# A change to a kernel

A Trainium2 kernel in raw Bass. Each change is traced through the code before it is run; then its result is given, and at the end why.

## The inputs

From the reference program:

~~~python
kernel_name = 'mk_adj_preln_d4_adj_512_2d96b9'
~~~

The reference program's inputs, by name, type and shape:

~~~text
x: float32 [3327, 512]
adj: int32 [3327, 3327]
L0_gnn_W_self: float32 [512, 512]
L0_gnn_b_self: float32 [512]
L0_gnn_W_nb: float32 [512, 512]
L0_gnn_b_nb: float32 [512]
L0_gnn_W_comb: float32 [1024, 512]
L0_gnn_b_comb: float32 [512]
L1_gnn_W: float32 [8, 512, 64]
L1_gnn_a: float32 [8, 128]
L2_gnn_W: float32 [4, 128, 128]
L2_gnn_a: float32 [4, 256]
L3_gnn_W: float32 [512, 512]
L3_gnn_a1: float32 [512]
L3_gnn_a2: float32 [512]
~~~

## The kernel

This version passes the check below. Parts that the changes do not touch are left out, as marked.

~~~python
import concourse.bass as bass
from concourse import mybir
from contextlib import ExitStack
N, D, P = 3327, 512, 128
NT = 26
LAST = N - (NT - 1) * P
NEG = -9000000000000000.0
HEADS = [1, 8, 4, 1]
FP32 = mybir.dt.float32
I32 = mybir.dt.int32
BF16 = mybir.dt.bfloat16
FP16 = mybir.dt.float16
U32 = mybir.dt.uint32
ALU = mybir.AluOpType
ACT = mybir.ActivationFunctionType
AX = mybir.AxisListType
NK = 16
LROW = 20
NSEG = 5
SEG = 666
PART = SEG + 8
HALF = 256
ROW = 2 * HALF + 8
WIDE = 2 * HALF + 16
LOW = -1e30
GUESS = float(0x5F3759DF - (1 << 30) - (1 << 22))
TILES_WITH = [26, 25, 21, 16, 11, 7, 4, 2, 1, 1, 1, 1, 1, 1, 1]
SLOTS = [sum(t < n for n in TILES_WITH) for t in range(NT)]
TOTAL = sum(SLOTS)
ORDER = [24, 23, 22] + [t for pair in zip([1, 2, 3, 0, 4, 5, 6, 7, 8, 9], [21, 20, 19, 18, 17, 16, 15, 14, 13, 12]) for t in pair] + [10, 11, 25]
FIRST = [sum(SLOTS[t] for t in ORDER[:s]) for s in range(NT + 1)]
NS = 32
FIRST_XV = 10
NX = 5
PAIRS = {1: 0, 2: 0, 3: 0, 4: 1, 5: 1, 6: 2, 7: 2, 8: 2, 15: 4}
def units(l, t):
    pairs = PAIRS[SLOTS[t]] if l == 1 else 0
    return [(2 * k, 2) for k in range(pairs)] + [(k, 1) for k in range(2 * pairs, SLOTS[t])]
def units_ahead(l, s):
    return sum(len(units(i, t)) for i in range(1, l + 1) for t in (ORDER if i < l else ORDER[:s]))
class Signals(dict):
    def __init__(self, nc, ctx, prefix):
        super().__init__()
        self.nc, self.ctx, self.prefix = nc, ctx, prefix
    def __missing__(self, name):
        self[name] = self.ctx.enter_context(self.nc.semaphore(self.prefix + name))
        return self[name]
class Steps:
    def __init__(self, e, sem):
        self.e, self.sem, self.n = e, sem, 0
    def __call__(self, instruction):
        instruction.then_inc(self.sem, 1)
        self.n += 1
    def wait(self):
        if self.n:
            self.e.wait_ge(self.sem, self.n)
def rows(t):
    return min(P, N - t * P)
def pieces(t):
    return [(0, P)] if t < NT - 1 else [(0, 112), (112, LAST)]
def places():
    base, before, held, at = {}, {}, [None] * NS, 0
    for l in range(4):
        for s, t in enumerate(ORDER):
            if at + SLOTS[t] > NS:
                at = 0
            base[l, s] = at
            for k in range(SLOTS[t]):
                before[l, s, k] = held[at]
                held[at] = (l, s, k)
                at += 1
    return base, before
def dense(nc, ctx, g, dr):
    f, WE, st, ident = g["f"], g["WE"], g["small"], g["ident"]
    S = Signals(nc, ctx, "n_")
    ps, ps2 = g["psum"][:, 0, :], g["psum"][:, 1, :]
    brow, ones = g["brow"], g["ones"]
    hT = f(0, 4 * N).rearrange("p (k n) -> p k n", n=N)
    WH = f(13312, NT * D).rearrange("p (t o) -> p t o", o=D)
    base = 13312 * 2
    DB, U = f(base, N), f(base + 3328, N)
    ADJ = f(base + 6656, N).bitcast(I32)
    V = f(base + 9984, N)
    PT = f(base + 13312, NT * P).rearrange("p (t i) -> p t i", i=P)
    WDB = f(base + 13312, 4 * P).rearrange("p (k i) -> p k i", i=P)
    assert base + 13312 + NT * P <= g["arena_words"]
    XT, YT, VT, H, HT, BI = (f(base + D * k, D) for k in range(6))
    W = f(base + 3328, 4 * D).rearrange("p (k o) -> p k o", k=4)
# ... lines 89 to 91 left out
    def got(e, name):
        e.wait_ge(S[name], 1)
        e.sem_clear(S[name])
    def step(e, name, instruction):
        instruction.then_inc(S[name], 1)
        e.wait_ge(S[name], 1)
        e.sem_clear(S[name])
    def sync(e):
        def at(i):
            return bass.ds(nc.s_assert_within(i * P - ((i + 7) >> 5), 0, N - P, skip_runtime_bounds_check_because="i < 26"), P)
        def move(dst, src, **how):
            e.dma_start(dst, src, **how).then_inc(S["moved"], 16)
            e.wait_ge(S["moved"], 16)
            e.sem_clear(S["moved"])
        def add_rows(l, i):
            move(XT, (dr["x"] if l <= 1 else dr["XS"][l - 2])[at(i), :])
            if l:
                move(YT, dr["Y"][at(i), :])
            if l == 1:
                move(VT, dr["V"][at(i), :])
            e.sem_inc(S["vector_turn"], 1)
            if l:
                got(e, "sync_turn")
                move((dr["out"] if l == 4 else dr["XS"][l - 1])[at(i), :], XT)
                if l < 4:
                    e.sem_inc(S["vector_turn"], 1)
        for l in range(4):
            NH, F = HEADS[l], D // HEADS[l]
            move(W.rearrange("p k o -> p (k o)"), dr["PW"][0 if l == 0 else l + 1])
            if l == 0:
                move(W2.rearrange("p k o -> p (k o)"), dr["PW"][1])
                move(brow[0:1, 0, :], dr["PB"])
                e.sem_inc(S["tensor_turn"], 1)
                got(e, "sync_turn")
# ... lines 126 to 156 left out
    def tensor(e):
        def product(w, n):
            for k in range(4):
                last = e.matmul(ps[:, 0:n], HT[:, k * P:(k + 1) * P], w(k), start=k == 0, stop=k == 3)
            return last
        for l in range(4):
            NH, F = HEADS[l], D // HEADS[l]
            if l == 0:
                got(e, "tensor_turn")
                e.matmul(ps, ones[0:1, :], brow[0:1, 0, :], start=True, stop=True).then_inc(S["vector_turn"], 1)
            with e.Fori(0, NT):
                got(e, "tensor_turn")
# ... lines 169 to 196 left out
    def vector(e):
        def v(instruction):
            step(e, "v_step", instruction)
# ... lines 200 to 215 left out
        for l in range(4):
            NH, F = HEADS[l], D // HEADS[l]
# ... lines 218 to 239 left out
            for h in range(NH):
                if l:
                    got(e, "vector_turn")
                    e.tensor_copy(WDB, WE[:, l - 1, :, h:h + 1].broadcast_to([P, 4, P])).then_inc(S["tensor_turn"], 1)
                    for q, (j, n) in enumerate(columns):
                        got(e, "vector_turn")
# ... lines 246 to 275 left out
    def scalar(e):
        for l in range(4):
            with e.Fori(0, NT):
                if l == 3:
                    got(e, "scalar_turn")
                    e.activation(VT, VT, ACT.Exp).then_inc(S["vector_turn"], 1)
                got(e, "scalar_turn")
                e.activation(H, XT, ACT.Relu, bias=st[:, 9:10], scale=st[:, 8:9]).then_inc(S["tensor_turn"], 1)
            for h in range(HEADS[l] if l else 0):
                with e.Fori(0, NT):
                    got(e, "scalar_turn")
                    e.activation(U, U, ACT.Exp, bias=st[:, 11:12], accum_out=st[:, 10:11]).then_inc(S["vector_turn"], 1)
    return dict(sync=sync, tensor=tensor, vector=vector, scalar=scalar)
def edges(nc, ctx, g, dr):
    f, psum = g["f"], g["psum"]
    ident, WE = g["ident"], g["WE"]
    S = Signals(nc, ctx, "s_")
    g["flag_set"] = S["flag"]
    at = [0]
    def take(n, shape=None, dt=None):
        v = f(at[0], n)
        at[0] += n
        if dt is not None:
            v = v.bitcast(dt)
        return v if shape is None else v.rearrange(shape[0], **shape[1])
    by_tile = lambda n: ("p (t c) -> p t c", dict(t=NT))
    X = take(NT * D, ("p (t o) -> p t o", dict(o=D)))
    WLF = [take(4 * WIDE) for _ in range(2)]
    W0 = [w[:, 0:4 * D].rearrange("p (k o) -> p k o", k=4) for w in WLF]
    WL = [w.rearrange("p (k a o) -> p k a o", k=4, a=2) for w in WLF]
    R = take(NT * LROW, by_tile(LROW))
    lists_at = at[0]
    LR = take(NT * LROW, by_tile(LROW))
    IDX, IDP, NID = take(NT * NK, by_tile(NK), U32), take(NT * NK, by_tile(NK), U32), take(NT, None, U32)
    EMPTY = take(NT * NK, by_tile(NK))
    assert at[0] - lists_at >= NSEG * PART // 2
    MARK = [f(lists_at, NSEG * PART // 2).bitcast(FP16)]
    SM = take(2 * NT * 8, ("p (a t h) -> p a t h", dict(a=2, h=8)))
    COUNT, FOUND, DEG, RDEG, CAP = (take(NT) for _ in range(5))
    HS = take(4 * NT, ("p (k t) -> p k t", dict(k=4)))
    B3, ones16 = take(HALF, None, BF16), take(P // 2, None, BF16)
    UPPER = take(P)
    NCL = NK + 1
    CLASS = take(NCL)
    KIND, AHEAD, ONES = take(NCL * NT), take(NCL * NT + 1), take(NCL * NT)
    RANK, RANK8 = take(NT), take(NT * 8, ("p (t c) -> p t c", dict(c=8)))
    RANKI, TILEI, TILEF, ADDR = take(NT, None, I32), take(NT, None, I32), take(NT), take(NT, None, U32)
    PICK, COLUMN, CAND2, tmp16 = take(NSEG * 8, None, U32), take(NSEG * 8), take(NSEG * 8), take(NK)
    START, EIGHT = take(NSEG), take(4, None, FP16)
    ST6, MV = take(NT * 6, ("p (t c) -> p t c", dict(c=6))), take(NT * 2, ("p (t c) -> p t c", dict(c=2)))
    RS, NM, HV, TT = take(NT), take(NT), take(NT), take(NT)
    hsum, mrow, fl, LONE = take(4), take(ROW), take(5), take(NT - 1)
    small = [take(20) for _ in range(2)]
    HH = [take(D) for _ in range(2)]
    H = HH[0]
    HT = [take(D, ("p (k i) -> p k i", dict(k=4))) for _ in range(2)]
    WO = [take(WIDE) for _ in range(2)]
    ring = at[0]
    GB = take(NS * WIDE, ("p (n o) -> p n o", dict(o=WIDE)))
    after = at[0]
    at[0] = ring
    S1, S2, PA, PB = (take(4 * D, ("p (k o) -> p k o", dict(k=4))) for _ in range(4))
    MARK += [take(NSEG * PART // 2, None, FP16) for _ in range(2)]
    RAW2 = take(D)
    ADJ = [take(NSEG * SEG)]
    TO = [WO[0][:, 0:D], WO[1][:, 0:D], take(D), take(D)]
    PARTS = [v[0:1, 0:HALF].bitcast(BF16) for v in (KIND, AHEAD, take(HALF))]
    assert at[0] <= after
    at[0] = after
    AB = [f(after + D * n, D) for n in range(6)]
    ADJ = [take(NSEG * SEG), take(NSEG * SEG), ADJ[0]]
    assert at[0] <= g["arena_words"], at[0]
    at[0] = after
    XV = [take(2 * D) for _ in range(NX)]
    E = [take(NK * 8) for _ in range(2)]
    most, rden = take(8), take(8)
    Y = [take(D) for _ in range(2)]
# ... lines 353 to 358 left out
    p_wh, p_sc = psum[:, 6:8, 0:HALF + 8], psum[:, 5, 0:16]
    first = [(1.7, ("turn", 0))] + [(3.5, ("mix", 0, k)) for k in range(4)] + [(3.5, ("bias", 0))]
    second = [(1.7, ("turn", 1))] + [(3.5, ("mix", 1, k)) for k in range(4)] + [(4.4, ("bias", 1))]
    own_work = [(1.95, ("own", t, part)) for t in range(NT) for part in range(2)]
    work = first + own_work[:8] + second + own_work[8:]
    total, spent = sum(w for w, _ in work), 0.0
    JOBS = [[] for _ in range(NT + 1)]
    for w, job in work:
        spent += w
        JOBS[next(t for t in range(NT + 1) if t == NT or spent <= total * (t + 1) / 26)].append(job)
    JOBS[18].append(("turn", 3))
    BANKS = [("turn", 0), ("mix", 0), ("turn", 1), ("mix", 1), ("turn", 3)]
    GROUPS = [(0, 5), (5, 13), (13, NT)]
    NORMS = {2: 0, 4: 1, 10: 2}
    BASE, BEFORE = places()
    XV_AFTER = [max(s, FIRST_XV + (s + 1) // 2) for s in range(NT)]
    STEP_OF_LAST = ORDER.index(NT - 1)
    SETUP = dict(ident=2, xpad=3, mark=9, eight=10, start=11, id=13, upper=15, mrow=20, ones=21, we=22, ones16=23, classes=24, line=25,
                 sm=26, cap=26 + len(set(SLOTS)))
    def bank(kind, which, k):
        return 4 * BANKS.index((kind, which)) + k
    def wait_pieces(e, name, t, n):
        e.wait_ge(S[name + "_0"], 16 * n)
        if t == NT - 1:
            e.wait_ge(S[name + "_1"], 16)
    def start_pieces(e, name, t, dst, src):
        for q, (a, b) in enumerate(pieces(t)):
            e.dma_start(dst(a, b), src(a, b)).then_inc(S[f"{name}_{q}"], 16)
    def wait_gather(e, l, s):
        e.wait_ge(S[f"gather{s % 8}"], 16 * (l * sum(SLOTS[t] for t in ORDER[s % 8::8]) + sum(SLOTS[t] for t in ORDER[s % 8:s + 1:8])))
    def wait_used(e, l, s, k):
        n = FIRST[s] + k + 1
        if l == 0:
            e.wait_ge(S["added"], adds_ahead(s) + max(k, 1))
        elif l < 3:
            e.wait_ge(S["summed"], units_ahead(l, s) + max(i for i, (first, _) in enumerate(units(l, ORDER[s])) if first <= k) + 1)
        else:
            e.wait_ge(S["blended"], n)
    def adds_ahead(s):
        return sum(max(SLOTS[t] - 1, 1) for t in ORDER[:s])
    def wait_num_read(e, l, s):
        if l < 3:
            e.wait_ge(S["x_new"], l * NT + s + 1)
        else:
            e.wait_ge(S["y"], s + 1)
    def ht_of(m, t):
        return HT[m % 2] if m >= NT else X[:, t, :].rearrange("p (k i) -> p k i", k=4)
    def wait_out(e, name, t):
        n = 4 if name == "tout" else 2
        e.wait_ge(S[f"{name}{t % n}_0"], 16 * (t // n + 1))
        if t == NT - 1:
            e.wait_ge(S[f"{name}{t % n}_1"], 16)
    def wait_products(e, m):
        if m < NT:
            e.wait_ge(S["own_self"], m + 1)
        else:
            e.wait_ge(S["proj"], m - NT + 1)
    def wait_stored(e, l, s):
        e.wait_ge(S[f"stored{s % 2}"], 16 * (l * NT // 2 + s // 2 + 1))
        if s == STEP_OF_LAST:
            e.wait_ge(S["stored_end"], 16 * (l + 1))
    def halves(v):
        return v.rearrange("p (a o) -> p a o", a=2)
    def sync(e):
        def load_adj(t):
            if t >= 3:
                e.wait_ge(S["mark"], t - 2)
            if t == NT - 1:
                e.wait_ge(S["adjpad"], 1)
            buf = ADJ[t % 3].bitcast(I32)
            start_pieces(e, f"adj{t % 3}", t, lambda a, b: buf[a:b, 0:N], lambda a, b: dr["adj"][t * P + a:t * P + b, :])
        def load_x(k):
            a, b = GROUPS[k]
            b = min(b, NT - 1)
            e.dma_start(X[:, a:b, :], dr["x"][a * P:b * P, :].rearrange("(t p) o -> p t o", p=P)).then_inc(S[f"x{k}"], 16)
            if k == 2:
                e.wait_ge(S["setup"], SETUP["xpad"])
                t = NT - 1
                start_pieces(e, "xc", t, lambda a, b: X[a:b, t, :], lambda a, b: dr["x"][t * P + a:t * P + b, :])
        def wl(i):
            e.wait_ge(S[("own_nb", "own_self")[i]], NT)
            e.wait_ge(S[f"pw{i}"], 16)
            e.wait_ge(S[f"pw{i + 2}"], 16)
            src = dr["PW"][i + 2].rearrange("p (k a o) -> p k a o", k=4, a=2)
            for a in range(2):
                e.dma_start(WL[i][:, :, a, 0:HALF], src[:, :, a, :]).then_inc(S[f"wl{i}"], 16)
        e.dma_start(g["brow"][0:1, 1, :], dr["b_comb"].rearrange("(a n) -> a n", a=1)).then_inc(S["bcomb"], 16)
        load_adj(0)
        e.dma_start(PA, dr["W_nb"].rearrange("(k p) o -> p k o", p=P)).then_inc(S["pa0"], 16)
        e.dma_start(PB, dr["W_comb"][D:2 * D, :].rearrange("(k p) o -> p k o", p=P)).then_inc(S["pb0"], 16)
        e.dma_start(g["bcol"], dr["b_nb"].rearrange("(k p) -> p k", p=P), allow_slow_non_contiguous=True).then_inc(S["bcol0"], 16)
        load_adj(1)
        load_x(0)
        load_adj(2)
        e.wait_ge(S["setup"], SETUP["mrow"])
        e.dma_start(dr["T"][0][N:N + 1, :], mrow[0:1, :]).then_inc(S["zero"], 16)
        for l, p in enumerate((32, 64, 64, 96)):
            e.dma_start(dr["T"][l][N + 1:N + 2, :], mrow[p:p + 1, :]).then_inc(S["empty_row"], 16)
            if l:
                e.dma_start(dr["T"][l][N:N + 1, :], mrow[0:1, :]).then_inc(S["zero"], 16)
        for t in range(NT + 1):
            if t + 3 < NT:
                load_adj(t + 3)
            if t in (1, 5):
                load_x((t + 3) // 4)
        e.wait_ge(S["mark"], NT - 1)
        for n in range(6):
            l, s = divmod(n, 2)
            l, NH = l + 1, HEADS[l + 1]
            F = D // NH
            if l < 3:
                src = dr[f"a{l}"][:, s * F:(s + 1) * F].rearrange("(q h) o -> q h o", q=1)
            else:
                src = dr[f"a3{s}"].rearrange("(q h o) -> q h o", q=1, h=1)
            e.dma_start(AB[n].rearrange("p (h o) -> p h o", h=NH), src.broadcast_to([P, NH, F])).then_inc(S["ab"], 16)
        for a, b in [(0, (NT - 1) * P)] + [((NT - 1) * P + a, (NT - 1) * P + b) for a, b in pieces(NT - 1)]:
            e.dma_start(dr["XV"][a:b, D:2 * D], dr["x"][a:b, :]).then_inc(S["x_kept"], 16)
        e.wait_ge(S["ranked"], 1)
        for t0, t1, n in ((0, NT - 1, P), (NT - 1, NT, LAST)):
            e.dma_start(dr["T"][0][t0 * P:t0 * P + (t1 - t0 - 1) * P + n, D:ROW].rearrange("(t p) c -> p t c", p=n),
                        RANK8[0:n, t0:t1, :]).then_inc(S["places"], 16)
        e.wait_ge(S["listed"], 16 * NT)
        e.dma_start(LR, dr["LIST"].rearrange("(p t) c -> p t c", t=NT)).then_inc(S["lists_in"], 16)
        wl(0)
        wl(1)
        for l in range(4):
            if l == 1:
                wait_products(e, 2 * NT - 1)
                e.wait_ge(S["mean"], 1)
                e.wait_ge(S["pw4"], 16)
                e.dma_start(WLF[0][:, 0:4 * D], dr["PW"][4]).then_inc(S["w_end"], 16)
            for s, t in enumerate(ORDER if l < 3 else []):
                buf = WO[s % 2]
                e.wait_ge(S["row" if l < 2 else "scored_row"], l * NT + s + 1)
                for q, (a, b) in enumerate(pieces(t)):
                    e.dma_start(dr["T"][l + 1][t * P + a:t * P + b, :], buf[a:b, 0:ROW]).then_inc(S["stored_end" if q else f"stored{s % 2}"], 16)
            if l < 2:
                e.wait_ge(S["mrow"], l + 1)
                e.dma_start(dr["T"][l + 1][N:N + 1, :], mrow[0:1, :]).then_inc(S["mean_out"], 16)
            elif l == 2:
                e.wait_ge(S["hsum"], 3)
                e.dma_start(dr["T"][3][N, 0:D].rearrange("(k p) -> p k", p=P), hsum, allow_slow_non_contiguous=True).then_inc(S["mean_out"], 16)
                e.dma_start(dr["T"][3][N:N + 1, D:ROW], mrow[0:1, HALF:HALF + 8]).then_inc(S["mean_out"], 16)
        for k in range(5):
            e.wait_ge(S[f"pw{k}"], 16)
        e.wait_ge(S["pb_out"], 16)
        e.wait_ge(S["out"], 16 * NT)
    def tensor(e):
        def prep_bank(n, fn):
            if n >= 2:
                e.wait_ge(S["bank_out"], n - 1)
            for c in range(3):
                fn(p_prep[n % 2], c)
            fn(p_prep[n % 2], 3).then_inc(S["bank_in"], 1)
        def turn(which):
            src = PA
            e.wait_ge(S["w3" if which == 3 else f"pa{which}"], 16)
            e.wait_ge(S["setup"], SETUP["ident"])
            for k in range(4):
                prep_bank(bank("turn", which, k),
                          lambda to, c: e.transpose(to[:, c * P:(c + 1) * P], src[:, c, k * P:(k + 1) * P], ident))
        def mix(which, k):
            w = (PB, S2)[which]
            e.wait_ge(S["bank_out"], bank("turn", which, 3) + 1)
            e.wait_ge(S[f"pb{which}"], 16)
            prep_bank(bank("mix", which, k),
                      lambda to, c: e.matmul(to, S1[:, c, k * P:(k + 1) * P], w[:, c, :], start=c == 0, stop=c == 3))
        def bias(which):
            w = (PB, S2)[which]
            e.wait_ge(S[f"bcol{which}"], 16)
            e.wait_ge(S[f"pb{which}"], 16)
            for c in range(4):
                last = e.matmul(p_bias[0:1, :], g["bcol"][:, c:c + 1], w[:, c, :], start=which == 0 and c == 0, stop=False)
            last.then_inc(S["bias_mm"], 1)
            if which:
                e.wait_ge(S["bcomb"], 16)
                e.wait_ge(S["setup"], SETUP["ones"])
                e.matmul(p_bias[0:1, :], g["ones"][0:1, 0:1], g["brow"][0:1, 1, :], start=False, stop=True).then_inc(S["bias_sum"], 1)
        def turn_rows(src, n, m):
            to = p_rows[m % 2] if m < NT else p_t
            if m >= NT:
                e.wait_ge(S["ht"], 4 * m)
            elif m >= 2:
                e.wait_ge(S["ht"], 4 * (m - 1))
            for k in range(4):
                last = e.transpose(to[:, k * P:k * P + n], src[0:n, k * P:(k + 1) * P], ident[0:n, 0:n])
            last.then_inc(S["tr"], 1)
        def node_tr(t, m, src=None):
            e.wait_ge(S["h"], m + 1)
            turn_rows((HH[m % 2] if m < NT else H) if src is None else src, rows(t), m)
        def own(t, part):
            n = rows(t)
            if t == 0 and part == 0:
                node_tr(0, 0)
                node_tr(1, 1)
                e.wait_ge(S["bank_out"], bank("mix", 0, 3) + 1)
            if part == 0:
                e.wait_ge(S["ht"], 4 * (t + 1))
                if t >= 2:
                    e.wait_ge(S["own_row"], t - 1)
            for k in (2 * part, 2 * part + 1):
                last = e.matmul(p_own[t % 2][0:n, :], ht_of(t, t)[:, k, 0:n], W0[0][:, k, :], start=k == 0, stop=k == 3)
            if part:
                last.then_inc(S["own_nb"], 1)
            elif t + 2 < NT:
                node_tr(t + 2, t + 2)
        def own_self(s):
            t = ORDER[s]
            n = rows(t)
            if s == 0:
                e.wait_ge(S["bank_out"], bank("mix", 1, 3) + 1)
                e.wait_ge(S["b3"], 3 * 16)
                e.wait_ge(S["setup"], SETUP["ones16"])
# ... lines 572 to 576 left out
            for k in range(4):
                e.matmul(p_own[s % 2][0:n, :], ht_of(t, t)[:, k, 0:n], W0[1][:, k, :], start=k == 0, stop=False)
            e.matmul(p_own[s % 2][0:n, :], ones16[0:3, 0:n], B3[0:3, :], start=False, stop=True).then_inc(S["own_self"], 1)
        def do(job):
            if job[0] == "turn":
                turn(job[1])
            elif job[0] == "mix":
                mix(job[1], job[2])
            elif job[0] == "bias":
                bias(job[1])
            else:
                own(job[1], job[2])
        for t in range(NT + 1):
            for job in JOBS[t]:
                do(job)
            if t == NT - 3:
                e.wait_ge(S["kinds"], 1)
                e.wait_ge(S["setup"], SETUP["ones"])
                e.wait_ge(S["bias_row"], 1)
                e.matmul(p_before, UPPER, KIND, start=True, stop=True)
                e.matmul(p_count, g["ones"], KIND, start=True, stop=True).then_inc(S["counts"], 1)
# ... lines 598 to 615 left out
        def scores_of(s):
            t, m = ORDER[s], 3 * NT + s
            n = rows(t)
            e.wait_ge(S["scored_row"], m - NT)
            for k in range(4):
                e.wait_ge(S["ht"], 4 * m + k + 1)
                last = e.matmul(p_sc[0:n, :], HT[m % 2][:, k, 0:n], WE[:, 2, k, :], start=k == 0, stop=k == 3)
            last.then_inc(S["proj"], 1)
        def sums(l, s, n):
            i, of = l * NT + s, units(l, ORDER[s])
            if n == 0:
                if l == 1 and s < 3:
                    e.wait_ge(S["v_row"], NT)
                    e.wait_ge(S["own_row"], NT)
                else:
                    wait_num_read(e, *(divmod(i - 3, NT) if s >= 3 else (l - 1, NT - 1)))
            e.wait_ge(S["weighed"], units_ahead(l, s) + n + 1)
            e.matmul(p_num[s % 3].rearrange("p (a o) -> p a o", a=2), ident, halves(GB[:, BASE[l, s] + of[n][0], :])[:, :, 0:HALF],
                     start=n == 0, stop=n == len(of) - 1).then_inc(S["summed"], 1)
        def mean(l):
            e.wait_ge(S["hsum"], l + 1)
            for a in range(2):
                for k in range(4):
                    last = e.matmul(p_t[0:1, a * HALF:(a + 1) * HALF], hsum[:, k:k + 1], WL[l][:, k, a, 0:HALF], start=k == 0, stop=k == 3)
            last.then_inc(S["mean"], 1)
            e.wait_ge(S["mrow"], l + 1)
# ... lines 642 to 664 left out
        for s, t in enumerate(ORDER):
# ... lines 666 to 675 left out
            for k in range(4):
                last = e.matmul(p_num[s % 3][0:n, :], HT[m % 2][:, k, 0:n], W0[0][:, k, :], start=k == 0, stop=k == 3)
            last.then_inc(S["proj"], 1)
    def scalar(e):
        def turn(which):
            if which == 1:
                e.wait_ge(S["bank_in"], bank("mix", 0, 3) + 1)
            if which == 3:
                e.wait_ge(S["bank_in"], bank("mix", 1, 3) + 1)
            for k in range(4):
                n = bank("turn", which, k)
                e.wait_ge(S["bank_in"], n + 1)
                e.activation(S1[:, k, :], p_prep[n % 2], ACT.Copy).then_inc(S["bank_out"], 1)
        def mix(which, k):
            n = bank("mix", which, k)
            e.wait_ge(S["bank_in"], n + 1)
            e.activation(W0[which][:, k, :], p_prep[n % 2], ACT.Copy).then_inc(S["bank_out"], 1)
        def bias(which):
            if which:
                e.wait_ge(S["bias_sum"], 1)
                e.activation(g["brow"][0:1, 0, :], p_bias[0:1, :], ACT.Copy).then_inc(S["bias_row"], 1)
        def node_h(to, t, m, scale, shift):
            n = rows(t)
            if m >= NT:
                e.wait_ge(S["tr"], m)
            elif m >= 2:
                e.wait_ge(S["tr"], m - 1)
            e.activation(to[0:n, 0:D], X[0:n, t, :], ACT.Relu, bias=shift[0:n, :], scale=scale[0:n, :]).then_inc(S["h"], 1)
        def first_h(t):
            e.wait_ge(S["ln0"], [a <= t < b for a, b in GROUPS].index(True) + 1)
            node_h(HH[t % 2], t, t, RS[:, t:t + 1], NM[:, t:t + 1])
        def node_ht(t, m, summed=True):
            n = rows(t)
            ht, src = ht_of(m, t), p_rows[m % 2] if m < NT else p_t
            e.wait_ge(S["tr"], m + 1)
            if m >= NT + 2:
                e.wait_ge(S["proj"], m - 2 - NT + 1)
            if not summed:
                e.activation(ht[:, :, 0:n], src.rearrange("p (k i) -> p k i", k=4)[:, :, 0:n], ACT.Copy).then_inc(S["ht"], 4)
                return
            for k in range(4):
                e.activation(ht[:, k, 0:n], p_t[:, k * P:k * P + n], ACT.Copy, accum_out=HS[:, k, t:t + 1]).then_inc(S["ht"], 1)
# ... lines 718 to 737 left out
        def own_self(s):
            t = ORDER[s]
            n = rows(t)
            e.wait_ge(S["own_self"], s + 1)
            if s < 2:
                wait_out(e, "tout", NT - 2 + s)
            else:
                wait_out(e, "vout", s - 2)
            e.activation(WO[s % 2][0:n, 0:D], p_own[s % 2][0:n, :], ACT.Copy).then_inc(S["v_row"], 1)
            e.wait_ge(S["v_row"], s + 1)
            start_pieces(e, f"vout{s % 2}", t, lambda a, b: dr["XV"][t * P + a:t * P + b, 0:D], lambda a, b: WO[s % 2][a:b, 0:D])
        def mark(t):
            wait_pieces(e, f"adj{t % 3}", t, t // 3 + 1)
            if t >= 3:
                e.wait_ge(S["scan"], t - 2)
            else:
                e.wait_ge(S["setup"], SETUP["mark"])
            e.activation(MARK[t % 3].rearrange("p (s n) -> p s n", s=NSEG)[:, :, 0:SEG], ADJ[t % 3].bitcast(I32).rearrange("p (s n) -> p s n", s=NSEG),
                         ACT.Sign, accum_out=COUNT[:, t:t + 1]).then_inc(S["mark"], 1)
        mark(0)
        mark(1)
        for t in range(NT + 1):
            if t + 2 < NT:
                mark(t + 2)
            for job in JOBS[t]:
                if job[0] == "turn":
                    turn(job[1])
                elif job[0] == "mix":
                    mix(job[1], job[2])
                elif job[0] == "bias":
                    bias(job[1])
                else:
                    own(job[1], job[2])
        def exp(l, s):
            j, w = (l - 1) * NT + s, SLOTS[ORDER[s]] * HEADS[l]
            e.wait_ge(S["shifted"], j + 1)
            e.activation(E[j % 2][:, 0:w], E[j % 2][:, 0:w], ACT.Exp).then_inc(S["exp"], 1)
        def wait_row_free(l, s):
            if s >= 2:
                wait_stored(e, l, s - 2)
            elif l:
                wait_stored(e, l - 1, NT - 2 + s)
            else:
                wait_out(e, "vout", NT - 2 + s)
        def products_out(l, s):
            t = ORDER[s]
            n, buf = rows(t), WO[s % 2]
            wait_products(e, (l + 1) * NT + s)
            wait_row_free(l, s)
            e.activation(halves(buf)[0:n, :, :], p_wh[0:n, :, :], ACT.Copy).then_inc(S["row"], 1)
            e.activation(SM[0:n, (l + 1) % 2, t, :], p_wh[0:n, 1, HALF:HALF + 8], ACT.Copy).then_inc(S["scored_row"], 1)
        def scores_out(s):
            t = ORDER[s]
            n = rows(t)
            wait_products(e, 3 * NT + s)
            e.activation(SM[0:n, 1, t, :], p_sc[0:n, 8:16], ACT.Copy)
            e.activation(WO[s % 2][0:n, D:ROW], p_sc[0:n, 0:8], ACT.Copy).then_inc(S["scored_row"], 1)
        def new_h(l, s):
            m = (l + 1) * NT + s
            e.wait_ge(S["ln"], l * NT + s + 1)
            if l == 2:
                wait_row_free(l, s)
            node_h(WO[s % 2] if l == 2 else H, ORDER[s], m, small[m % 2][:, 8:9], small[m % 2][:, 9:10])
        def elu(s):
            e.wait_ge(S["summed"], units_ahead(2, s + 1))
            if s >= 2:
                e.wait_ge(S["x_new"], 2 * NT + s - 1)
            e.activation(Y[s % 2], p_num[s % 3], ACT.Relu, scale=-1.0).then_inc(S["below"], 1)
            e.wait_ge(S["below"], s + 1)
            e.activation(Y[s % 2], Y[s % 2], ACT.Exp, scale=-1.0).then_inc(S["elu"], 1)
        def mean_row(l):
            e.wait_ge(S["mean"], l + 1)
            if l:
                e.wait_ge(S["mean_out"], 16)
            else:
                e.wait_ge(S["zero"], 4 * 16)
            for a in range(2):
                last = e.activation(mrow[0:1, a * (HALF + 8):a * (HALF + 8) + HALF], p_t[0:1, a * HALF:(a + 1) * HALF], ACT.Copy)
            last.then_inc(S["mrow"], 1)
        for s in range(NT):
            own_self(s)
        for l in range(2):
            e.wait_ge(S["own_self"], NT)
            e.wait_ge(S[f"pw{l}"], 16)
            e.wait_ge(S["reduced"], 2 * (l + 1))
            for a in range(2):
# ... lines 824 to 843 left out
                    node_ht(ORDER[r - 4], (l + 1) * NT + r - 4)
                if r < NT:
                    exp(l, r)
                if 0 <= r - 3 < NT:
                    new_h(l, r - 3)
            if l == 1:
                mean_row(1)
        for r in range(1, NT + 2):
            if r - 1 < NT:
                exp(3, r - 1)
            if 0 <= r - 2 < NT:
                node_ht(ORDER[r - 2], 4 * NT + r - 2, False)
    def gpsimd(e):
        setup = Steps(e, S["setup"])
        def memset(to, value):
            setup.wait()
            setup(e.memset(to, value))
        def identity_in(to, op):
            memset(to, 0.0 if op == ALU.not_equal else 1.0)
            fill, pattern, mult = (1.0, [[-1, P]], 1) if op == ALU.not_equal else (0.0, [[1, P]], -1)
            setup.wait()
            setup(e.affine_select(out=to, in_=to, compare_op=op, fill=fill, base=0, pattern=pattern, channel_multiplier=mult))
        def iota(to, pattern, base, mult):
            setup.wait()
            setup(e.iota(to, pattern=pattern, base=base, channel_multiplier=mult, allow_small_or_imprecise_dtypes=True))
        identity_in(ident, ALU.not_equal)
        memset(X[96:P, NT - 1, :], 0.0)
        for m in range(3):
            memset(MARK[m], 1.0)
            memset(ADJ[m][:, N:], 0.0)
        memset(EIGHT, 1.0)
        iota(START, [[SEG, NSEG]], 1, 0)
        memset(R.rearrange("p t c -> p (t c)"), 0.0)
        iota(R[:, :, 17], [[P, NT]], 0, 1)
        identity_in(UPPER, ALU.is_gt)
        memset(mrow, 0.0)
        memset(mrow[0:1, D:ROW], float(N))
        memset(mrow[32:33, D:ROW], float(N + 1))
        memset(mrow[64:65, HALF:HALF + 8], LOW)
        memset(mrow[96:97, D:ROW], LOW)
        memset(g["ones"], 1.0)
        memset(WE.rearrange("p l k h -> p (l k h)"), 0.0)
        memset(ones16, 1.0)
        iota(CLASS, [[-1, NCL]], NK, 0)
        memset(ONES, 1.0)
        memset(SM.rearrange("p a t h -> p (a t h)"), 0.0)
        for n in sorted(set(SLOTS), reverse=True):
            memset(CAP[:, SLOTS.index(n):], float(n))
        assert setup.n == SETUP["cap"]
        e.wait_ge(S["bank_in"], bank("turn", 0, 3) + 1)
        e.dma_start(PA, dr["W_self"].rearrange("(k p) o -> p k o", p=P)).then_inc(S["pa1"], 16)
        e.dma_start(S2, dr["W_comb"][0:D, :].rearrange("(k p) o -> p k o", p=P)).then_inc(S["pb1"], 16)
        e.wait_ge(S["bias_mm"], 1)
        e.dma_start(g["bcol"], dr["b_self"].rearrange("(k p) -> p k", p=P), allow_slow_non_contiguous=True).then_inc(S["bcol1"], 16)
        whole, left = g["brow"][0:1, 0, :], g["brow"][0:1, 1, :]
        split = Steps(e, S["bias_split"])
        e.wait_ge(S["bias_row"], 1)
        split(e.tensor_copy(PARTS[0], whole))
        split.wait()
        split(e.tensor_tensor(left, whole, PARTS[0], ALU.subtract))
        split.wait()
        split(e.tensor_copy(PARTS[1], left))
        split.wait()
        split(e.tensor_tensor(PARTS[2], left, PARTS[1], ALU.subtract))
        split.wait()
        for k in range(3):
            e.dma_start(B3[k:k + 1, :], PARTS[k]).then_inc(S["b3"], 16)
        def keep(which):
            src = (W0[0], W0[1], S2, PB, S1)[which]
            e.dma_start(dr["PW"][which], src.rearrange("p k o -> p (k o)")).then_inc(S[f"pw{which}"], 16)
        raw = RAW2.rearrange("p (h o) -> p h o", h=4)
        e.dma_start(raw, dr["W2"].rearrange("h p o -> p h o")).then_inc(S["w2"], 16)
        e.wait_ge(S["bank_in"], bank("turn", 1, 3) + 1)
        e.dma_start(PA, dr["W3"].rearrange("(k p) o -> p k o", p=P)).then_inc(S["w3"], 16)
        e.wait_ge(S["w2"], 16)
        e.wait_ge(S["bank_out"], bank("mix", 0, 3) + 1)
        e.wait_ge(S["bias_mm"], 1)
        quarters = [[(0, 1), (1, -1), (2, -1), (3, -1)], [(1, 1), (0, 1), (3, -1), (2, 1)],
                    [(2, 1), (3, 1), (0, 1), (1, -1)], [(3, 1), (2, -1), (1, 1), (0, 1)]]
        ham = Steps(e, S["hamilton"])
        for q in range(4):
            for b in range(4):
                c, sign = quarters[q][b]
                dst = PB[:, b, :].rearrange("p (h q o) -> p h q o", h=4, q=4)[:, :, q, :]
                ham(e.tensor_scalar(dst, raw[:, :, c * 32:(c + 1) * 32], float(sign), None, ALU.mult))
        e.wait_ge(S["bank_out"], bank("mix", 1, 3) + 1)
        e.wait_ge(S["bias_mm"], 2)
        for h in range(8):
            e.dma_start(S2[:, :, h * 64:(h + 1) * 64], dr["W1"][h].rearrange("(k p) o -> p k o", p=P)).then_inc(S["w1"], 16)
        ham.wait()
        keep(0)
        keep(1)
        e.dma_start(dr["PB"], whole).then_inc(S["pb_out"], 16)
        keep(3)
        e.wait_ge(S["w1"], 8 * 16)
        keep(2)
        e.wait_ge(S["mark"], NT - 3)
        e.memset(ADJ[(NT - 1) % 3][96:P, :], 0.0).then_inc(S["adjpad"], 1)
        e.wait_ge(S["bank_out"], bank("turn", 3, 3) + 1)
        keep(4)
        e.wait_ge(S["ranked"], 1)
        for t in range(NT):
            e.wait_ge(S["searched"], t + 1)
            e.indirect_dma_start(dr["LIST"], bass.IndirectOffsetOnAxis(ap=ADDR[:, t:t + 1], axis=0), R[:, t, :], None,
                                 bounds_check=NT * P - 1, oob_is_err=False).then_inc(S["listed"], 16)
        def rows_of(l, s):
            t = ORDER[s]
            if s >= 8:
                wait_used(e, l, s - 8, SLOTS[ORDER[s - 8]] - 1)
            for k in range(SLOTS[t]):
                old = BEFORE[l, s, k]
                if old is not None:
                    wait_used(e, *old)
                e.indirect_dma_start(GB[:, BASE[l, s] + k, 0:ROW], None, dr["T"][l],
                                     bass.IndirectOffsetOnAxis(ap=(IDP if l else IDX)[:, t, k:k + 1], axis=0)).then_inc(S[f"gather{s % 8}"], 16)
        e.wait_ge(S["scan"], NT)
        e.wait_ge(S["reduced"], 6)
        e.wait_ge(S["pw4"], 16)
        for t in range(NT - 4, NT):
            wait_out(e, "tout", t)
        e.wait_ge(S["zero"], 4 * 16)
        e.wait_ge(S["empty_row"], 4 * 16)
        e.wait_ge(S["places"], 32)
        e.wait_ge(S["idx"], 1)
        for r in range(NT):
            rows_of(0, r)
            for s in (s for s in range(NT) if XV_AFTER[s] == r):
                if s == 0:
                    for t in (NT - 2, NT - 1):
                        wait_out(e, "vout", t)
                    e.wait_ge(S["x_kept"], 3 * 16)
                if s >= NX:
                    e.wait_ge(S["x_new"], s - NX + 1)
                e.indirect_dma_start(XV[s % NX], None, dr["XV"], bass.IndirectOffsetOnAxis(ap=NID[:, ORDER[s]:ORDER[s] + 1], axis=0),
                                     bounds_check=N - 1, oob_is_err=False).then_inc(S[f"xv{s % NX}"], 16)
        for l in (1, 2, 3):
            for s in (NT - 2, NT - 1, STEP_OF_LAST):
                wait_stored(e, l - 1, s)
            if l == 1:
                e.wait_ge(S["moved"], NT)
            lag = 8 if l == 3 else 0
            for s in range(NT + lag):
                if ORDER[s:s + 1] == [NT - 1]:
                    e.wait_ge(S["mean_out"], 16 * (l if l < 3 else 4))
                if s < NT:
                    rows_of(l, s)
                if l == 3 and s >= lag:
                    e.wait_ge(S["y"], s - lag + 1)
                    t = ORDER[s - lag]
                    e.indirect_dma_start(dr["out"], bass.IndirectOffsetOnAxis(ap=NID[:, t:t + 1], axis=0), X[:, t, :], None,
                                         bounds_check=N - 1, oob_is_err=False).then_inc(S["out"], 16)
    def vector(e):
        searched = Steps(e, S["searched"])
        def rsqrt(chain, y, var, hv, t, free=None):
            chain.wait()
            chain(e.tensor_scalar(hv, var, 1e-5, -0.5, ALU.add, ALU.mult))
            yield
            chain.wait()
            if free:
                e.wait_ge(S["h"], free)
            chain(e.tensor_scalar(y.bitcast(I32), hv.bitcast(I32), -0.5, GUESS, ALU.mult, ALU.add))
            yield
            for _ in range(3):
                chain.wait()
                chain(e.tensor_scalar(t, hv, y, y, ALU.mult, ALU.mult))
                yield
                chain.wait()
# ... lines 1011 to 1042 left out
        def go(work, n=1):
            for _ in range(n):
                next(work, None)
        place = Steps(e, S["place_step"])
        def rank():
# ... lines 1048 to 1053 left out
            place.wait()
            e.tensor_tensor(kind, CLASS.unsqueeze(2).broadcast_to([P, NCL, NT]), R[:, :, NK].unsqueeze(1).broadcast_to([P, NCL, NT]),
                            ALU.is_equal).then_inc(S["kinds"], 1)
            yield
# ... lines 1058 to 1071 left out
            yield
            place.wait()
            place(e.tensor_copy(RANKI, RANK))
            e.tensor_copy(RANK8, RANK.unsqueeze(2).broadcast_to([P, NT, 8]))
            yield
            place.wait()
            place(e.tensor_scalar(TILEI, RANKI, 7, None, ALU.arith_shift_right))
            yield
            place.wait()
            place(e.tensor_scalar(TILEF, TILEI, float(1 - NT * P), None, ALU.mult))
            yield
            place.wait()
            e.scalar_tensor_tensor(ADDR, RANK, float(NT), TILEF, ALU.mult, ALU.add).then_inc(S["ranked"], 1)
            yield
        none = iter(())
        rnk = rank()
        for t in range(NT):
            nrm = first_norm(NORMS[t]) if t in NORMS else none
            if t in NORMS:
                e.wait_ge(S[f"x{NORMS[t]}"], 16)
                if NORMS[t] == 2:
                    wait_pieces(e, "xc", NT - 1, 1)
            n_norm = 4 if t in NORMS else 0
            n_rank = 1 if t >= NT - 2 else 0
            searched.wait()
            go(rnk, n_rank)
            e.wait_ge(S["mark"], t + 1)
            if t == 0:
                e.wait_ge(S["setup"], SETUP["id"])
            for s in range(NSEG):
                picked = e.max_index(PICK[:, s * 8:s * 8 + 8], EIGHT, MARK[t % 3][:, s * PART:(s + 1) * PART])
                if s == NSEG - 1:
                    picked.then_inc(S["scan"], 1)
                go(nrm, n_norm)
                go(rnk, n_rank)
            r = R[:, t, 0:NK]
            pick, column = (v.rearrange("p (s k) -> p s k", k=8) for v in (PICK, COLUMN))
            e.wait_ge(S["scan"], t + 1)
            scan_step(e.tensor_tensor(column, pick, START.unsqueeze(2).broadcast_to([P, NSEG, 8]), ALU.add))
            go(nrm, 2 * n_norm)
            go(rnk, n_rank)
            scan_step.wait()
            scan_step(e.scalar_tensor_tensor(COLUMN, PICK, float(SEG), COLUMN, ALU.is_lt, ALU.mult))
            go(nrm, 2 * n_norm)
            go(rnk, n_rank)
            scan_step.wait()
            scan_step(e.max(r[:, 0:8], COLUMN))
            go(nrm, n_norm)
            go(rnk, n_rank)
            scan_step.wait()
            scan_step(e.match_replace(CAND2, r[:, 0:8], COLUMN, 0.0))
            go(nrm, 40)
            go(rnk, 4 * n_rank)
            scan_step.wait()
            searched(e.max(r[:, 8:16], CAND2))
        e.wait_ge(S["ab"], 6 * 16)
        e.wait_ge(S["bank_out"], bank("turn", 3, 3) + 1)
        for l in (1, 2, 3):
            if l == 1:
                e.wait_ge(S["w1"], 8 * 16)
            elif l == 2:
                e.wait_ge(S["hamilton"], 16)
            NH = HEADS[l]
            for s in range(2):
                n = 2 * (l - 1) + s
                if n:
                    e.wait_ge(S["reduced"], n)
                place(e.tensor_tensor(PA, (S2, PB, S1)[l - 1], AB[n].unsqueeze(1).broadcast_to([P, 4, D]), ALU.mult))
                place.wait()
                e.tensor_reduce(WE[:, l - 1, :, 8 - 8 * s:8 - 8 * s + NH], PA.rearrange("p k (h o) -> p k h o", h=NH), AX.X,
                                ALU.add).then_inc(S["reduced"], 1)
        e.wait_ge(S["lists_in"], 16)
        lists = LR[:, :, 0:NK]
        place(e.tensor_scalar(EMPTY, lists, 0.0, float(N + 2), ALU.is_equal, ALU.mult))
        place(e.tensor_copy(NID, LR[:, :, 17]))
        place(e.tensor_scalar(DEG, LR[:, :, NK], 1.0, None, ALU.max))
        place.wait()
        place(e.tensor_scalar(EMPTY[:, NT - 1, 0:1], lists[:, NT - 1, 0:1], 0.0, float(N + 1), ALU.is_equal, ALU.mult))
        place.wait()
        e.scalar_tensor_tensor(IDX, lists, -1.0, EMPTY, ALU.add, ALU.add).then_inc(S["idx"], 1)
        place(e.reciprocal(RDEG, DEG))
        place.wait()
        place(e.tensor_scalar(LONE, LR[:, 0:NT - 1, 0], 0.0, None, ALU.is_equal))
        place(e.tensor_tensor(CAP, LR[:, :, NK], CAP, ALU.subtract))
        place.wait()
        place(e.tensor_scalar(EMPTY, R[:, :, 0:NK], 0.0, None, ALU.is_gt))
        place.wait()
        place(e.tensor_reduce(FOUND, EMPTY, AX.X, ALU.add))
        place.wait()
        place(e.tensor_tensor(COUNT, COUNT, FOUND, ALU.not_equal))
        place.wait()
        place(e.tensor_reduce(fl[:, 0:1], COUNT, AX.X, ALU.max))
        place(e.tensor_reduce(fl[:, 1:2], R[:, :, NK - 1], AX.X, ALU.max))
        place(e.tensor_reduce(fl[:, 2:3], CAP, AX.X, ALU.max))
        place(e.tensor_reduce(fl[:, 3:4], LONE, AX.X, ALU.max))
        place.wait()
        e.tensor_reduce(fl[:, 4:5], fl[:, 0:4], AX.X, ALU.max).then_inc(S["fl"], 1)
        ln, added, soft, blend = (Steps(e, S[n]) for n in ("ln_step", "added", "soft_step", "blended"))
        def norm(l, s):
            m = (l + 1) * NT + s
            st, x = small[m % 2], X[:, ORDER[s], :]
            e.wait_ge(S["x_new"], l * NT + s + 1)
            ln(e.bn_stats(st[:, 0:6], x))
            yield
            ln.wait()
            ln(e.bn_aggr(st[:, 6:8], st[:, 0:6]))
            yield
            yield from rsqrt(ln, st[:, 8:9], st[:, 7:8], st[:, 13:14], st[:, 14:15], m - 1)
            ln.wait()
            e.scalar_tensor_tensor(st[:, 9:10], st[:, 6:7], -1.0, st[:, 8:9], ALU.mult, ALU.mult).then_inc(S["ln"], 1)
            yield
        def mean_h(l):
            e.wait_ge(S["ht"], 4 * (l + 2) * NT)
            if l:
                e.wait_ge(S["mean"], l)
            place(e.tensor_reduce(hsum, HS, AX.X, ALU.add))
            place.wait()
            e.tensor_scalar(hsum, hsum, 1.0 / N, None, ALU.mult).then_inc(S["hsum"], 1)
        def own_added(s):
            t, xv = ORDER[s], XV[s % NX]
            e.wait_ge(S[f"xv{s % NX}"], 16 * (s // NX + 1))
            e.wait_ge(S["added"], adds_ahead(s + 1))
            own(e.scalar_tensor_tensor(X[:, t, :], X[:, t, :], RDEG[:, t:t + 1], xv[:, 0:D], ALU.mult, ALU.add))
            yield
            own.wait()
            e.scalar_tensor_tensor(X[:, t, :], X[:, t, :], 0.0, xv[:, D:2 * D], ALU.max, ALU.add).then_inc(S["x_new"], 1)
            yield
        own = Steps(e, S["own_step"])
        for r in range(NT + 1):
            finished = [s for s in range(NT) if XV_AFTER[s] == r - 1]
            nrm = (step for s in finished for step in norm(0, s))
            for s in finished:
                fin = own_added(s)
                go(fin)
                if s > finished[0]:
# ... lines 1207 to 1226 left out
        def weights_of(l, s):
            j, n, NH = (l - 1) * NT + s, SLOTS[ORDER[s]], HEADS[l]
            return j, n, NH, E[j % 2][:, 0:n * NH].rearrange("p (k h) -> p k h", h=NH)
        def shifted(l, s):
# ... lines 1231 to 1237 left out
            if l == 3 and s >= 2:
                e.wait_ge(S["blended"], FIRST[s - 1])
            soft(e.tensor_tensor(u, d, SM[:, l % 2, t, 0:NH].unsqueeze(1).broadcast_to([P, n, NH]), ALU.add))
            yield
            soft.wait()
# ... lines 1243 to 1247 left out
            soft.wait()
            e.tensor_tensor(u, u, most[:, 0:NH].unsqueeze(1).broadcast_to([P, n, NH]), ALU.subtract).then_inc(S["shifted"], 1)
            yield
        def normalized(l, s):
            j, n, NH, u = weights_of(l, s)
            e.wait_ge(S["exp"], j + 1)
            soft(e.tensor_reduce(rden[:, 0:NH], u.rearrange("p k h -> p h k"), AX.X, ALU.add))
            yield
            soft.wait()
            soft(e.reciprocal(rden[:, 0:NH], rden[:, 0:NH]))
            yield
            soft.wait()
            e.tensor_tensor(u, u, rden[:, 0:NH].unsqueeze(1).broadcast_to([P, n, NH]), ALU.mult).then_inc(S["normalized"], 1)
            yield
        pair = Steps(e, S["pair_step"])
        def weigh(l, s):
            j, n, NH, u = weights_of(l, s)
            def row(k):
                return halves(GB[:, BASE[l, s] + k, :])[:, :, 0:HALF]
            def weighed(k):
                both = row(k).rearrange("p a (h o) -> p a h o", o=D // NH)
                p = u[:, k, :].rearrange("p (a h) -> p a h", a=2).unsqueeze(3).broadcast_to([P, 2, NH // 2, D // NH])
                e.wait_ge(S["normalized"], j + 1)
                return e.tensor_tensor(both, both, p, ALU.mult)
# ... lines 1272 to 1350 left out
_W = {"W_self": "L0_gnn_W_self", "b_self": "L0_gnn_b_self", "W_nb": "L0_gnn_W_nb", "b_nb": "L0_gnn_b_nb",
      "W_comb": "L0_gnn_W_comb", "b_comb": "L0_gnn_b_comb", "W1": "L1_gnn_W", "a1": "L1_gnn_a",
      "W2": "L2_gnn_W", "a2": "L2_gnn_a", "W3": "L3_gnn_W", "a30": "L3_gnn_a1", "a31": "L3_gnn_a2"}
def program(nc, ins, out):
    dr = {k: ins[v] for k, v in _W.items()}
    dr.update(x=ins["x"], adj=ins["adj"], out=out)
    with ExitStack() as ctx:
        def scratch(name, shape):
            return nc.dram_tensor(name, shape, FP32, kind="Internal").ap()
        dr["PW"] = scratch("PW", [5, P, 4 * D])
        dr["PB"] = scratch("PB", [1, D])
        dr["XS"] = scratch("XS", [3, N, D])
        dr["Y"] = scratch("Y", [N, D])
# ... lines 1364 to 1371 left out
        arena = ctx.enter_context(nc.sbuf_tensor("arena", [P, words], FP32))
        misc = ctx.enter_context(nc.sbuf_tensor("misc", [P, 1536], FP32))
        flag = ctx.enter_context(nc.sbuf_tensor("flag", [P, 1], I32))
        psum = ctx.enter_context(nc.psum_tensor("psum", [P, 8, D], FP32))
        def f(o, n):
            return arena[:, o:o + n]
        g = {"f": f, "arena_words": words, "ident": misc[:, 0:128], "ones": misc[:, 128:256],
             "WE": misc[:, 256:448].rearrange("p (l k h) -> p l k h", l=3, k=4),
             "bcol": misc[:, 448:452], "small": misc[:, 460:500],
             "brow": misc[:, 512:1536].rearrange("p (a n) -> p a n", a=2),
             "flag": flag[:, :], "psum": psum}
        sparse, general = edges(nc, ctx, g, dr), dense(nc, ctx, g, dr)
        all_out = ctx.enter_context(nc.semaphore("all_out"))
        def both(name):
            def emit(e):
                sparse[name](e)
                if name == "sync":
                    e.sem_inc(all_out, 1)
                e.wait_ge(g["flag_set"], 1)
                full = e.value_load(g["flag"][0:1, 0:1], min_val=0, max_val=1)
                with e.If(full == 1):
                    e.wait_ge(all_out, 1)
                    general[name](e)
            return emit
# ... lines 1396 to 1401 left out
_INS = ["x", "adj", *_W.values()]
def kernel(**inputs):
# ... lines 1404 to 1409 left out
    for name in _INS:
        a = _np.ascontiguousarray(inputs[name])
        arrays[f"in_{name}"] = a
        args[name] = nc.dram_tensor(f"in_{name}", a.shape, _mybir.dt.from_np(a.dtype), kind="ExternalInput").ap()
    out = nc.dram_tensor("out_0", (N, D), _mybir.dt.float32, kind="ExternalOutput").ap()
# ... lines 1415 to 1418 left out
~~~

## The check

Each version is built for the chip and then run in the instruction-level simulator with its race detector on. The run must end, and the outputs must be finite and agree with the reference within bounds. A version can fail by a data race, a semaphore race, a deadlock, NaN or inf, wrong values, a read of memory that it has not written, or a refusal by the build. The simulator fills memory that was never written with NaN and refuses most reads of bytes that still belong to an earlier tile.

## Change 1, to the kernel above

~~~diff
--- before.py
+++ after.py
@@ -471,6 +471,19 @@
             else:
                 src = dr[f"a3{s}"].rearrange("(q h o) -> q h o", q=1, h=1)
             e.dma_start(AB[n].rearrange("p (h o) -> p h o", h=NH), src.broadcast_to([P, NH, F])).then_inc(S["ab"], 16)
+        for which in range(5):
+            src = (W0[0], W0[1], S2, PB, S1)[which]
+            if which == 0:
+                e.wait_ge(S["bank_out"], bank("mix", 1, 3) + 1)
+            elif which == 2:
+                e.wait_ge(S["w1"], 8 * 16)
+            elif which == 3:
+                e.wait_ge(S["hamilton"], 16)
+            elif which == 4:
+                e.wait_ge(S["bank_out"], bank("turn", 3, 3) + 1)
+            e.dma_start(dr["PW"][which], src.rearrange("p k o -> p (k o)")).then_inc(S[f"pw{which}"], 16)
+        e.wait_ge(S["bias_row"], 1)
+        e.dma_start(dr["PB"], g["brow"][0:1, 0, :]).then_inc(S["pb_out"], 16)
         for a, b in [(0, (NT - 1) * P)] + [((NT - 1) * P + a, (NT - 1) * P + b) for a, b in pieces(NT - 1)]:
             e.dma_start(dr["XV"][a:b, D:2 * D], dr["x"][a:b, :]).then_inc(S["x_kept"], 16)
         e.wait_ge(S["ranked"], 1)
@@ -908,9 +921,6 @@
         split.wait()
         for k in range(3):
             e.dma_start(B3[k:k + 1, :], PARTS[k]).then_inc(S["b3"], 16)
-        def keep(which):
-            src = (W0[0], W0[1], S2, PB, S1)[which]
-            e.dma_start(dr["PW"][which], src.rearrange("p k o -> p (k o)")).then_inc(S[f"pw{which}"], 16)
         raw = RAW2.rearrange("p (h o) -> p h o", h=4)
         e.dma_start(raw, dr["W2"].rearrange("h p o -> p h o")).then_inc(S["w2"], 16)
         e.wait_ge(S["bank_in"], bank("turn", 1, 3) + 1)
@@ -931,16 +941,8 @@
         for h in range(8):
             e.dma_start(S2[:, :, h * 64:(h + 1) * 64], dr["W1"][h].rearrange("(k p) o -> p k o", p=P)).then_inc(S["w1"], 16)
         ham.wait()
-        keep(0)
-        keep(1)
-        e.dma_start(dr["PB"], whole).then_inc(S["pb_out"], 16)
-        keep(3)
-        e.wait_ge(S["w1"], 8 * 16)
-        keep(2)
         e.wait_ge(S["mark"], NT - 3)
         e.memset(ADJ[(NT - 1) % 3][96:P, :], 0.0).then_inc(S["adjpad"], 1)
-        e.wait_ge(S["bank_out"], bank("turn", 3, 3) + 1)
-        keep(4)
         e.wait_ge(S["ranked"], 1)
         for t in range(NT):
             e.wait_ge(S["searched"], t + 1)
@@ -1136,7 +1138,8 @@
                 n = 2 * (l - 1) + s
                 if n:
                     e.wait_ge(S["reduced"], n)
-                place(e.tensor_tensor(PA, (S2, PB, S1)[l - 1], AB[n].unsqueeze(1).broadcast_to([P, 4, D]), ALU.mult))
+                for k in range(4):
+                    place(e.tensor_tensor(PA[:, k, :], (S2, PB, S1)[l - 1][:, k, :], AB[n], ALU.mult))
                 place.wait()
                 e.tensor_reduce(WE[:, l - 1, :, 8 - 8 * s:8 - 8 * s + NH], PA.rearrange("p k (h o) -> p k h o", h=NH), AX.X,
                                 ALU.add).then_inc(S["reduced"], 1)
~~~

### Trace

1. The hunks.
- Hunk 1 (sync, after the six `AB` loads): adds five DMAs SBUF→`dr["PW"][which]` from `W0[0], W0[1], S2, PB, S1`, incrementing `pw0`..`pw4` by 16, with waits on `bank_out`, `w1`, `hamilton`, `bank_out`; then a wait on `bias_row` and a DMA `brow[0:1, 0, :]`→`dr["PB"]` on `pb_out`.
- Hunk 2 (gpsimd): removes the helper `keep`.
- Hunk 3 (gpsimd): removes `keep(0..4)`, the `PB` store, the wait `w1 >= 128` and the wait `bank_out >= bank("turn", 3, 3) + 1`.
- Hunk 4 (vector): one `tensor_tensor` into `PA` becomes four, one for each `PA[:, k, :]`, with `AB[n]` unbroadcast; each increments `place_step`.

2. Bank numbers. `BANKS` gives turn 0 → 0..3, mix 0 → 4..7, turn 1 → 8..11, mix 1 → 12..15, turn 3 → 16..19. So `bank("mix", 1, 3) + 1` = 16 and `bank("turn", 3, 3) + 1` = 20. Only the scalar copies increment `bank_out`, one each, in bank order.

3. Can the new sync waits close a cycle? They stand after all `load_adj` calls and `e.wait_ge(S["mark"], NT - 1)`.
- `load_adj(25)` waits on `adjpad`. Gpsimd still gives it after `ham.wait()` and `mark >= 23`; the removed waits only bring it earlier.
- Job placement: `first` = 19.2, `second` = 20.1, `own_work` = 101.4, total 140.7, 5.41 per step. `second` ends at 19.2 + 15.6 + 20.1 = 54.9, so bias 1 falls in `JOBS[10]`; turn 3 is in `JOBS[18]`.
- `bank_out >= 16`, `bias_row >= 1` come from scalar jobs at t ≤ 10, which need `mark(12)` and earlier, all loaded before the new block.
- `w1 >= 128`: gpsimd issues the eight loads after `bank_out >= 16` and `bias_mm >= 2`. `hamilton >= 16`: 4 × 4 `ham(...)` ops after `w2`, `bank_out >= 8`, `bias_mm >= 1`. Neither needs later sync work.
- `bank_out >= 20`: tensor `turn(3)` needs `w3`, issued by gpsimd after `bank_in >= 12`.
- Scalar `mark(25)` is issued at t = 23, after its t = 18 jobs, so these counts are reached early anyway.
The scalar and tensor `own` lines are partly left out. In the printed lines nothing ahead of these increments waits on `x_kept`, `places`, `lists_in` or `pw*`, so no cycle appears.

4. Who writes each source before the moved read?
- `W0[0]`: scalar `mix(0, k)`, banks 4..7; `W0[1]`: `mix(1, k)`, banks 12..15. The wait for 16 before `which == 0` covers both, and `which == 1` follows on the same sequencer after that wait.
- `S2`: first `W_comb[0:D]` (`pb1`), then the eight `W1` head loads. The full 128 = 8 × 16 means all eight have landed; the Trainium skill, "DMA: Bandwidth & Descriptors", says only the full increment proves landing, and the wait here takes the full total of the semaphore.
- `PB`: 16 gpsimd `tensor_scalar` writes, each with `then_inc` through `ham`; the wait for 16 is the same count `ham.wait()` used.
- `S1`: scalar `turn(3)` copies, banks 16..19, count 20.
- `brow[0:1, 0, :]`: scalar `bias(1)` writes it and increments `bias_row` once. Gpsimd only reads `whole` and writes `left`, which is `brow[0:1, 1, :]`.
Every source is written before its read.

5. Who overwrites the sources afterwards, and does it wait for the moved reads?
- `WL[i]` shares `WLF[i]` with `W0[i]`. Sync `wl(i)` waits `pw{i}` and `pw{i + 2}` for 16 before loading, unchanged, now for DMAs of its own queue; the wait is on the completion semaphore, not on queue order.
- `S1, S2, PA, PB` lie inside `GB` (`at[0] = ring`): `S1` words 0..2047, `S2` 2048..4095, `PA` 4096..6143, `PB` 6144..8191. Gpsimd gathers into `GB` start at slot 0 (528 words each), so `S2` (slots 3..7) and `PB` (slots 11..15) are overwritten early in layer 0.
- Before the gathers gpsimd waits `scan >= NT`, `reduced >= 6`, `pw4 >= 16`, then `places >= 32`, `idx >= 1`. It has no wait on `pw2` or `pw3`.

6. The question: what orders the reads of `S2` (`pw2`) and `PB` (`pw3`) before the gathers? In the passing version all keeps were issued by gpsimd itself, `keep(4)` last, and the gathers came on the same gpsimd queue. There every one of those DMAs posts on all 16 engines, and a later descriptor's completion on an engine's queue implies earlier ones finished reading (the Trainium skill, same page). So `pw4` covered the reads of `pw2` and `pw3`.
After the change the five DMAs come from sync in order 0..4, `pw4` still last. Each has 128 partitions on both sides (`[128, 2048]`), so k = 16 and all use the same ring on each of the 16 engines. By the same statement, when `pw4`'s descriptors complete on an engine, the earlier descriptors of that ring have finished reading, and the semaphore write is strongly ordered after earlier writes from that engine. The warning that completion is not FIFO per issuing engine concerns a later DMA with fewer engines; here k is equal. So `pw4 >= 16` still implies the reads of `S2` and `PB` are over.
A second chain through `wl(0)` does not help: it waits `own_nb`, `pw0`, `pw2`, but the layer-0 gathers that first overwrite `S2` and `PB` do not wait on it. The closure rests on `pw4` alone. How the race detector treats this ordering between DMAs of one queue, the Trainium skill does not say. One difference stays: the overwriting gathers are now on a different queue from the reads.

7. Removed waits on gpsimd. `w1 >= 128` guarded only `keep(2)`; `bank_out >= 20` guarded only `keep(4)`. The next instructions, the `adjpad` memset and the `LIST` scatters, touch `ADJ[1]`, `ADDR`, `R`, and keep their own waits (`mark`, `ranked`, `searched`). `ADJ[25 % 3]` = `ADJ[1]` lies after `after`, clear of the weights. The gathers regain both facts through `reduced >= 6`, since vector waits `w1` and `bank_out >= 20` first.

8. Delay to later sync work. The `x_kept` DMAs and `places` now follow the new waits; their consumers wait by semaphore. `w_end` still waits `pw4`. Scalar waits `pw{l}` after `own_self >= NT`; those increments arrive. Each `pw` gets exactly one DMA, as before. DMA from SBUF to DRAM without cast is legal on sync; fp32 on both sides.

9. Hunk 4. `PA[:, k, :]`, source `[:, k, :]` and `AB[n]` = `f(after + D * n, D)` are all `[128, 512]` fp32 from partition 0, same quadrant. The four writes are disjoint. `place.wait()` uses the running count `self.n`, so it waits for all four: n = 0 adds 4, n = 5 brings the added total to 24. Overwriting `PA` after the previous reduce is guarded by `reduced >= n` ahead of the first of the four. For n = 0, tensor's `turn(3)` read of `PA` is over at `bank_out >= 20`. The values equal the broadcast product. No printed line on another engine waits on `place_step` with a constant.

10. Weighing. No fault is certain. Deadlock closes in step 3, first reads in step 4, the vector split in step 9. The riskiest new access is the sync read of `S2` and `PB` against the gpsimd gathers into `GB`; it is closed by `e.wait_ge(S["pw4"], 16)`, the last of five equal 16-engine DMAs on one queue. A data race report there is the possible failure. The forecast is a pass.

Verdict before the run: it passes the check (chance of passing: 66 in 100).

### Result

The version passed the check. It also gave the right result on a Trainium2 chip.

## Why change 1 passed

A near version failed with a data race:

~~~text
RaceCondition: Serialization hazard (Pool instruction with Q7 core 6 writing SBUF partitions 96-111 then Pool instruction with Q7 core 0 writing SBUF partitions 96-111): the earlier instruction is Pool instruction #68 and engine Pool is only synchronized with Pool instructions through #47 when the current instruction issues; two Q7 cores both reading, or both writing, the same 16 SBUF partitions at the same time can corrupt data and hang the Pool engine (seen on trn2 hardware). Make the Pool engine wait for the earlier instruction's completion before it issues the current one.
Earlier instruction:
[cut]
~~~

From that version to this one:

~~~diff
--- before.py
+++ after.py
@@ -941,4 +941,5 @@
         for h in range(8):
             e.dma_start(S2[:, :, h * 64:(h + 1) * 64], dr["W1"][h].rearrange("(k p) o -> p k o", p=P)).then_inc(S["w1"], 16)
+        ham.wait()
         e.wait_ge(S["mark"], NT - 3)
         e.memset(ADJ[(NT - 1) % 3][96:P, :], 0.0).then_inc(S["adjpad"], 1)
~~~

The weak place is the gpsimd block that lost its `keep` calls. `ham.wait()` looks as if it only guarded `keep(3)`, but it also orders the 16 `ham(e.tensor_scalar(dst, ...))` writes to `PB` before `e.memset(ADJ[(NT - 1) % 3][96:P, :], 0.0)`. It did so in the original kernel, and this version keeps it.

The rule comes from the message: two Q7 cores writing the same 16 partitions at once can corrupt data and hang Pool, even at different addresses. Cores count from the operand's start partition. The `PB` writes start at 0, so core 6 holds 96-111; the memset starts at 96, so core 0 holds 96-111.

Without `ham.wait()`, the only waits between them are on `bank_out` and `mark`, which scalar increments, and on `bias_mm`, which tensor increments; none of them depends on the `ham` writes. The text is cut, so the pair is likely: #68 the last `ham` write, #47 the last `split` operation. Five DMAs and 16 `ham` writes follow it, and 47 + 21 = 68. Only this gap fits: the printed lines make the last `split` operation the 42nd Pool instruction (35 + 3 + 4), so the numbers themselves are not confirmed. The near version on a chip: not run.

The moved stores hold through their waits on `bank_out` (16, 20), `w1`, `hamilton` and `bias_row`. The gathers into `GB` follow `e.wait_ge(S["pw4"], 16)`, the last of the five stores on the sync queue.

The trace in hindsight. Steps 4 to 6 and 9 decided the forecast; their counts recount correctly. The risk the near version shows was missed: step 7 cleared the memset by address and by `mark`, without crediting `ham.wait()`, which step 3 names only for deadlock.

Step 6 is false in "The closure rests on `pw4` alone": the gathers also wait `places >= 32` and `idx >= 1` (behind `lists_in`), each behind a later 128-partition DMA on the sync queue (the first of the two `places` DMAs, as the second has 127 partitions, and the `lists_in` load), so three waits rest on the same queue rule.

Step 3 rested on left-out `own` lines. The pass settles step 6's doubt: the detector reported no race between the `S2`/`PB` reads and the gathers.

To carry over. When DMAs are moved off gpsimd, check each wait beside them for a second duty before dropping it: a Pool write that starts at another partition than an earlier Pool write to the same partitions needs a wait from which that write's completion follows, or an explicit drain, even at different addresses.
